# A change to a kernel

A Trainium2 kernel in raw Bass. Each change is traced through the code before it is run; then its result is given, and at the end why.

## The inputs

The reference program's inputs, by name, type and shape:

~~~text
x: float32 [2, 1024, 256]
ctx_1024: float32 [2, 77, 256]
mask_Bx1xS2_if1: int32 [2, 1, 77]
L0_attn_w_attn: float32 [256, 768]
L0_attn_b_attn: float32 [768]
L0_attn_w_proj: float32 [256, 256]
L0_attn_b_proj: float32 [256]
L0_xattn_Wq: float32 [256, 256]
L0_xattn_bq: float32 [256]
L0_xattn_Wk: float32 [256, 256]
L0_xattn_bk: float32 [256]
L0_xattn_Wv: float32 [256, 256]
L0_xattn_bv: float32 [256]
L0_xattn_Wo: float32 [256, 256]
L0_xattn_bo: float32 [256]
L0_ffn_centroids: float32 [8, 256]
L0_ffn_ln_g: float32 [8, 256]
L0_ffn_ln_b: float32 [8, 256]
L0_ffn_w1: float32 [8, 1024, 256]
L0_ffn_b1: float32 [8, 1024]
L0_ffn_w2: float32 [8, 256, 1024]
L0_ffn_b2: float32 [8, 256]
L1_attn_W_qkv: float32 [256, 3072]
L1_attn_b_qkv: float32 [3072]
L1_attn_W_out: float32 [1024, 256]
L1_attn_b_out: float32 [256]
L1_xattn_w_q: float32 [256, 256]
L1_xattn_b_q: float32 [256]
L1_xattn_w_k: float32 [256, 256]
L1_xattn_b_k: float32 [256]
L1_xattn_w_v: float32 [256, 256]
L1_xattn_b_v: float32 [256]
L1_xattn_w_o: float32 [256, 256]
L1_xattn_b_o: float32 [256]
L1_ffn_ln1_w: float32 [256]
L1_ffn_ln2_w: float32 [256]
L1_ffn_wq: float32 [256, 256]
L1_ffn_wk: float32 [256, 256]
L1_ffn_wv: float32 [256, 256]
L1_ffn_wo: float32 [256, 256]
L1_ffn_gate_w: float32 [8, 256]
L1_ffn_w1: float32 [8, 512, 256]
L1_ffn_w2: float32 [8, 256, 512]
L1_ffn_w3: float32 [8, 512, 256]
~~~

## The kernel

This version passes the check below. Parts that the changes do not touch are left out, as marked.

~~~python
import numpy as np
import concourse.bass as bass
from concourse import mybir
from contextlib import ExitStack
F32 = mybir.dt.float32
BF16 = mybir.dt.bfloat16
I32 = mybir.dt.int32
ALU = mybir.AluOpType
ACT = mybir.ActivationFunctionType
AX = mybir.AxisListType
B, S, D = 2, 1024, 256
T = B * S
P = 128
NT = T // P
KD = D // P
C = 256
NC = T // C
CT = C // P
SC = 77
HEADS = 16
E = 8
R = 256
# ... lines 23 to 52 left out
def wait(eng, sem, value):
    if not isinstance(value, int) or value > 0:
        eng.wait_ge(sem, value)
def zero_products(pe, G, bank, n):
    for _ in range(n):
        pe.matmul(bank, G["zerosb"][:, 0:P], G["zerosb"][:], start=True, stop=True)
class ResidualBias:
    def __init__(self, st, G, bias):
        self.X, self.bias = G["X"], bias
        self.rows, self.loaded = st.sb("bias", [P, 1, D]), st.sem("bias_loaded")
    def load(self, pool):
        pool.dma_start(self.rows[:, 0, :], self.bias.partition_broadcast(P)).then_inc(self.loaded, 16)
    def add(self, pool):
# ... lines 66 to 68 left out
class Stage:
# ... lines 70 to 78 left out
    def sb(self, name, shape, dt=F32):
        return self.ctx.enter_context(self.nc.sbuf_tensor(f"{self.name}_{name}", shape, dt))
    def ps(self, name, shape, dt=F32):
        return self.ctx.enter_context(self.nc.psum_tensor(f"{self.name}_{name}", shape, dt))
    def sem(self, name):
        self.sems.append(self.nc.alloc_semaphore(name=f"{self.name}_{name}"))
        return self.sems[-1]
    def block(self):
        return self.nc.Block()
class TokenWeights:
    def __init__(self, nc, G, tag, *, wo=None, wf=None, bf=None, fscale=None, wv=None, bv=None, gate=None, ln2=None,
                 rope=False):
        self.nc, self.G, self.tag, self.given = nc, G, tag, dict(wo=wo, wf=wf, bf=bf, fscale=fscale, wv=wv, bv=bv,
                                                                 gate=gate, ln2=ln2)
# ... lines 93 to 96 left out
    def __enter__(self):
        self.home = Stage(self.nc, self.tag + "w")
        sb, given = self.home.sb, self.given
# ... lines 100 to 104 left out
        def rows(name):
            w = given[name]
            return tile(name, [P, w.shape[0] // P, w.shape[1]], lambda t: t[:], w.rearrange("(k p) n -> p k n", p=P))
        def per_part(name):
# ... lines 109 to 125 left out
    def load(self, eng):
        for dst, src in self.loads:
            eng.dma_start(dst, src).then_inc(self.loaded, 16)
class ContextWeights:
# ... lines 130 to 133 left out
        sb, (ctxT, mask, layers) = self.home.sb, self.given
# ... lines 135 to 147 left out
    def load(self, eng):
        for dst, src in self.loads:
            eng.dma_start(dst, src).then_inc(self.loaded, 16)
def setup_stage(nc, G, x, context, weights):
    with Stage(nc, "init") as st:
        filled, shaped, done = st.sem("filled"), st.sem("shaped"), st.sem("done")
        mS = st.sb("maskS", [P, P])
        mT = st.sb("maskT", [P, P])
        counted = st.sem("counted")
# ... lines 157 to 163 stand in the diff
            def _(sp):
                context.load(sp)
                sp.dma_start(G["X"][:], x.rearrange("(t p) d -> p t d", p=P)).then_inc(G["x_loaded"], 16)
                weights.load(sp)
            @block.gpsimd
            def _(pool):
# ... lines 170 to 175 left out
                def select(t, view, pattern, base, mult, op, fill):
                    pool.affine_select(out=view, in_=view, compare_op=op, fill=fill, base=base,
                                       pattern=pattern, channel_multiplier=mult).then_inc(shaped, 1)
                select(None, G["ident"][:], [[-1, P]], 0, 1, ALU.not_equal, 1.0)
                select(None, mS[:], [[-1, P]], 0, 1, ALU.is_ge, NEG)
                select(None, mT[:], [[1, P]], 0, -1, ALU.is_ge, NEG)
                select(None, G["sel16"][:].rearrange("p (a r) -> p a r", r=32), [[-32, 4], [0, 32]], -16, 1,
# ... lines 183 to 189 stand in the diff
                dve.tensor_copy(G["identb"][:], G["ident"][:])
                dve.tensor_copy(G["maskS"][:], mS[:])
# ... lines 192 to 195 left out
                dve.memset(G["zerosb"][:], 0.0)
                for n, name in enumerate(whole_numbers):
# ... lines 198 to 204 stand in the diff
    v_parts = max(1, v_cols // 512)
    n_rows_units = CT * v_parts if v_cols else (CT if "gate" in has else 0)
# ... lines 207 to 214 left out
    with Stage(nc, tag) as st:
# ... lines 216 to 219 left out
        w_ld, n_loads = weights.loaded, weights.n
# ... lines 221 to 243 left out
        if HPG:
            vst = [st.sb(f"v{p}", [P, HPG // heads_group, CT, heads_group, hd + 1]) for p in range(2)]
        psY = [st.ps(f"psY{p}", [P, CT, D]) for p in range(2)]
        psX = [st.ps(f"psX{p}", [P, CT, KD, P]) for p in range(2)]
# ... lines 248 to 253 stand in the diff
        pu_ready, act_free, dve_free = st.sem("proj_ready"), st.sem("proj_free_act"), st.sem("proj_free_dve")
        keep_y = norm in ("ln_ln", "ln_rms")
# ... lines 256 to 261 left out
            z = xn if norm == "rms" else [st.sb(f"z{p}", [P, CT, D]) for p in range(2)]
# ... lines 263 to 301 left out
        def store_last(eng, which):
            if which == 0 and v_cols:
                eng.wait_ge(dve_free, NC * sum(dve_frees))
# ... lines 305 to 310 left out
        def all_stored(eng, last):
            for p in range(2):
                if NS:
                    eng.wait_ge(f_out[p], (NC // 2 - (last and p == LAST % 2)) * max(1, NS) * store_per_use)
                if v_cols:
                    eng.wait_ge(v_out[p], (NC // 2 - (last and p == LAST % 2)) * 16)
        with st.block() as block:
            @block.sync
            def _(sp):
                def step(front, back):
                    if front and attn is not None:
                        c, p, r = front
                        wait(sp, y_ready, c - 1)
                        sp.dma_start(ot[p][:], attn[:, c * C:(c + 1) * C].rearrange("(k p) t -> p k t", p=P)
                                     ).then_inc(o_ld[p], 16)
                    if not back:
                        for dst, src, sem in later_loads:
                            sp.dma_start(dst, src).then_inc(sem, 16)
# ... lines 329 to 335 stand in the diff
                    c, p, r = chunk(LAST)
                    sp.wait_ge(xn_ready if norm == "rms" else z_ready, NC)
                    sp.dma_start(rows_out[c * C:(c + 1) * C, :].rearrange("(t p) d -> p t d", p=P), z[p][:]
# ... lines 339 to 344 left out
            def _(pool):
                if rows_out is not None:
                    def step(front, back):
# ... lines 348 to 350 left out
                        pool.wait_ge(xn_ready if norm == "rms" else z_ready, c + 1)
# ... lines 352 to 354 left out
                    for p in range(2):
                        pool.wait_ge(z_out[p], (NC // 2 - p) * 16)
                    return
                if wide is not None:
# ... lines 359 to 368 left out
                    for b in range(2):
                        pool.wait_ge(fb_out[b], NC * NS // 2 * 16)
# ... lines 371 to 379 left out
            def _(pe):
# ... lines 381 to 387 left out
                def step(first, front, back):
                    if first and attn is not None:
                        c, p, r = first
                        if c == 0:
                            pe.wait_ge(w_ld, n_loads)
                        pe.wait_ge(o_ld[p], 16 * (r + 1))
                        wait(pe, y_free, c - 1)
                        for t in range(CT):
                            for k in range(kf):
                                mm = pe.matmul(psY[p][:, t, :], ot[p][:, k, t * P:(t + 1) * P], wo[:, k, :],
                                               start=(k == 0), stop=(k == kf - 1))
                        mm.then_inc(y_ready, 1)
                    if back:
                        c, p, r = back
                        if c == 0:
                            pe.wait_ge(w_ld, n_loads)
# ... lines 404 to 412 left out
                        for n, job in enumerate(jobs[:NU]):
# ... lines 414 to 416 left out
                            for k in range(KD):
                                if job[0] == "f":
                                    m = job[1]
                                    mm = pe.matmul(psP[slot][:, 0:C], wfs[:, k, m * P:(m + 1) * P], xT[p][:, k, :],
                                                   start=(k == 0), stop=(k == KD - 1))
                                elif v_cols:
                                    w = min(512, v_cols)
                                    _, t, v = job
                                    mm = pe.matmul(psP[slot][:, 0:w], xT[p][:, k, t * P:(t + 1) * P],
                                                   wvs[:, k, v * w:(v + 1) * w], start=(k == 0), stop=(k == KD - 1))
                                else:
                                    t = job[1]
                                    mm = pe.matmul(psP[slot][:, 0:E], xT[p][:, k, t * P:(t + 1) * P], wg[:, k, :],
# ... lines 430 to 441 left out
            def _(act):
# ... lines 443 to 451 left out
                def projections(middle):
# ... lines 453 to 455 left out
                    for s in range(NS):
# ... lines 457 to 473 left out
                        for i, u in enumerate(us):
# ... lines 475 to 478 left out
                            ins = act.activation(fo[b][:, i, :], psP[slot][:, 0:C], form, bias=bias)
                            if wide is None:
                                ins = act.activation(parts[b][:, i, 0, :], psP[slot][:, 0:C], form, bias=bias)
                            ins.then_inc(act_free, 1)
# ... lines 483 to 525 left out
            def _(dve):
# ... lines 527 to 529 left out
                if ln2s is not None:
                    dve.wait_ge(w_ld, n_loads)
                if x_loaded is not None:
                    dve.wait_ge(x_loaded, 16)
                dve.drain()
                def moments(src, rms):
                    for t in range(CT):
                        dve.bn_stats(stats[:, t, :], src(t))
                    dve.drain()
                    for t in range(CT):
                        ins = dve.bn_aggr(mv[:, t, :], stats[:, t, :])
                    if rms:
                        dve.drain()
                        dve.tensor_tensor(ms[:, :, 0:1], mv[:, :, 0:1], mv[:, :, 0:1], ALU.mult)
                        dve.drain()
                        ins = dve.tensor_tensor(ms[:, :, 1:2], ms[:, :, 0:1], mv[:, :, 1:2], ALU.add)
                    ins.then_inc(var_ready, 1)
                def inverse_root(c, q):
                    dve.wait_ge(sd_ready, c * passes + q + 1)
                    dve.reciprocal(rs[:], sd[:])
                    dve.drain()
                def row_of(c, t):
                    return resid[:, bass.ds(c * CT + t, 1), :].rearrange("p t d -> p (t d)")
                def first_moments(front):
                    c, p, r = front
                    if attn is not None:
                        rows = resid[:, bass.ds(c * CT, CT), :]
# ... lines 557 to 562 stand in the diff
                    inverse_root(c, 0)
                    wait(dve, turned, c - 1)
                    if norm == "rms":
# ... lines 566 to 568 left out
                    for t in range(CT):
                        if norm == "rms":
                            ins = dve.tensor_scalar(xn[p][:, t, :], row_of(c, t), rs[:, t, :], None, ALU.mult)
                        else:
                            ins = dve.tensor_scalar(xn[p][:, t, :], row_of(c, t), mv[:, t, 0:1], rs[:, t, :],
                                                    ALU.subtract, ALU.mult)
                    if norm == "ln":
                        ins.then_inc(xn_ready, 1)
                    elif norm == "rms":
                        dve.drain()
                        dve.tensor_tensor(xn[p][:], xn[p][:], ln2s[:].unsqueeze(1).broadcast_to([P, CT, D]), ALU.mult).then_inc(xn_ready, 1)
                    else:
                        ins.then_inc(kept_ready if norm == "ln_rms" else xn_ready, 1)
                        dve.drain()
                        moments(lambda t: xn[p][:, t, :], norm == "ln_rms")
                def normalise_again(front):
                    c, p, r = front
                    inverse_root(c, 1)
                    if norm == "ln_ln":
                        wait(dve, z_out[p], r * 16)
                        for t in range(CT):
                            ins = dve.tensor_scalar(z[p][:, t, :], xn[p][:, t, :],
                                                    mv[:, t, 0:1], rs[:, t, :], ALU.subtract, ALU.mult)
                        ins.then_inc(z_ready, 1)
                    else:
                        dve.wait_ge(y_kept, c + 1)
                        for t in range(CT):
                            ins = dve.tensor_scalar(xn[p][:, t, :], xn[p][:, t, :], rs[:, t, :], None, ALU.mult)
                        ins.then_inc(xn_ready, 1)
                def rotate(back):
                    c, p, r = back
                    if c == 0:
                        dve.wait_ge(w_ld, n_loads)
# ... lines 602 to 605 left out
                    dve.drain()
                    wait(dve, first_cast, c - 1)
                    dve.tensor_tensor(fo[p][:], straight[p][:], swapped[p][:], ALU.add).then_inc(rotated, 1)
                    dve.drain()
# ... lines 610 to 622 left out
                def values(middle):
                    c, p, r = middle
                    if c == 0:
                        dve.wait_ge(w_ld, n_loads)
# ... lines 627 to 633 left out
                    for t in range(CT):
                        for v in range(v_parts):
# ... lines 636 to 638 left out
                            if v_cols:
# ... lines 640 to 643 left out
                                if bvs is not None:
                                    dve.tensor_tensor(out, src, bvs[:, v * w:(v + 1) * w].rearrange(
                                        "p (g h r) -> p g h r", r=hd, h=heads_group), ALU.add).then_inc(dve_free, 1)
# ... lines 647 to 686 left out
        ready, stored, done = st.sem("ready"), st.sem("stored"), st.sem("done")
# ... lines 688 to 749 left out
    kt, sem = G["ctx_keys"][layer], G["ctx_loaded"][layer]
    loads = []
    for kind, parts in enumerate((CROSS_MAIN, CROSS_REST)):
# ... lines 753 to 762 left out
def cross_attention_stage(nc, G, tag, *, layer, q, o, masked, n_loads, bias, prefetch):
# ... lines 764 to 768 left out
    ROWS_K = [slice(64 * e, 64 * e + MAX_ROW) for e in range(2)]
    MAIN_K = [slice(64 * e, 64 * e + MAX_ROW + 2) for e in range(2)]
    REST_K = [slice(64 * e, 64 * e + CROSS_MAX) for e in range(2)]
    RING = 3
# ... lines 773 to 807 left out
        stored = [st.sem(f"stored{p}") for p in range(3)]
# ... lines 809 to 817 left out
        def load(eng, g, kind):
            for dst, src in loads_of(g, kind):
                eng.dma_start(dst, src).then_inc((main_ld, rest_ld)[kind][g % 4], 16)
# ... lines 821 to 1006 left out
def narrow_attention_stage(nc, G, tag, *, q, k, v, o, causal=False, bias=None, prefetch):
# ... lines 1008 to 1012 left out
    MAIN = [slice(64 * e, 64 * e + MAX_ROW) for e in range(2)]
    MAIN_MAX = [slice(64 * e, 64 * e + MAX_ROW + 2) for e in range(2)]
    RING = 4
    LAG = 3
    VC = hd + 1
# ... lines 1018 to 1022 left out
    NPER = len(periods)
# ... lines 1024 to 1042 left out
    whole = sum(cost(s) for s in stream(1))
# ... lines 1044 to 1047 left out
    CUT = NPOS
# ... lines 1049 to 1051 left out
        first = stream(g)[len(steps[0]) + 4:] if g == 0 else stream(g)[CUT:]
# ... lines 1053 to 1098 left out
        stored = [st.sem(f"stored{p}") for p in range(3)]
# ... lines 1100 to 1131 left out
                def load(g):
                    if g == 2:
                        sp.wait_ge(ones_set[1], 4)
                    wait(sp, pv_done, (g - 2) * NUG)
                    for which in range(2):
                        load_main(sp, g, which)
                    for which in range(2):
                        load_rest(sp, g, which)
# ... lines 1140 to 1391 left out
def wide_attention_stage(nc, G, tag, *, q, k, qb, kb, v, o, sums, bias, prefetch):
# ... lines 1393 to 1398 left out
    RING = QT
    NADD = 6
    added_at = (1, 1, 2, 3, 4, 4, 5, 6)
    with Stage(nc, tag) as st:
# ... lines 1403 to 1419 left out
        psR = st.ps("rows", [P, 2, 512])
# ... lines 1421 to 1434 left out
        stored = [st.sem(f"stored{w}") for w in range(2)]
        late_bias = ResidualBias(st, G, bias)
        with st.block() as block:
# ... lines 1438 to 1683 left out
            def _(dve):
# ... lines 1685 to 1687 left out
                dve.drain()
                dve.memset(G["tick"][:], 0.0).then_inc(set_up, 1)
                def maximum(piece, w, j):
                    g, p, r = piece
                    dve.wait_ge(s_ready, (2 * g + w) * ROWS + j + 1)
                    dve.tensor_reduce(mxw[:, j % 2, :, j // 2:j // 2 + 1], psR[:], AX.X, ALU.max).then_inc(s_free, 1)
                def join_maxima(piece, w):
                    dve.drain()
                    wait(dve, mt_ready, 2 * piece[0] + w)
                    dve.tensor_tensor(mx[:], mxw[:, 0], mxw[:, 1], ALU.max).then_inc(mx_ready, 1)
                def negate_max(piece, w):
# ... lines 1699 to 1704 left out
                    dve.drain()
                    dve.scalar_tensor_tensor(parts[:, 1, :], psR[0:ROWS, 0, 0:P], -1.0, parts[:, 0, :],
                                             ALU.mult, ALU.subtract).then_inc(mt_done, 1)
                def invert(u):
# ... lines 1709 to 1711 left out
                    dve.drain()
                    dve.reciprocal(inv[:], total[:]).then_inc(inv_done, 1)
                def normalize(u, w, r):
                    dve.wait_ge(rec_in, 16 * 2 * (u + 1))
                    wait(dve, stored[w], r * 16)
                    dve.wait_ge(o_copied, u + 1)
                    dve.tensor_tensor(on[w][:], osb[w][:], rec[:], ALU.mult).then_inc(o_done, 1)
# ... lines 1719 to 1749 left out
                two_halves_peeled(dve, n_groups, step)
def n_pieces(K):
# ... lines 1752 to 1758 stand in the diff
    NF = F // P
# ... lines 1760 to 1766 stand in the diff
        eq, cand, l2 = st.sb("eq", [P, NT, E]), st.sb("cand", [P, NT, E]), st.sb("l2", [P, NT, E])
        first = st.sb("first", [P, NT])
        oh = st.sb("onehot", [P, E, KN], BF16)
        before = st.sb("earlier", [P, 1 + E * KN])
        count_i, count = st.sb("count_i", [P, E], I32), st.sb("count", [P, E])
        base, delta = st.sb("base", [P, 1 + E]), st.sb("delta", [P, E])
        ge, owner, table = st.sb("ge", [P, NJ, E - 1]), st.sb("owner", [P, NJ]), st.sb("table", [1, NJ], I32)
        pos, posr = st.sb("pos", [P, E, KN]), st.sb("posr", [P, KN])
        pos_i, block_i, slot_i = (st.sb(n, [P, KN], I32) for n in ("pos_i", "block_i", "slot_i"))
        in_block = st.sb("in_block", [P, KN, NB], BF16)
        by_tile = st.sb("by_tile", [P, KN, 2, NB], BF16)
# ... lines 1778 to 1783 stand in the diff
        table_ready, blocks_ready = st.sem("table_ready"), st.sem("blocks_ready")
        tiles_ready, slots_ready = st.sem("tiles_ready"), st.sem("slots_ready")
        inverted, indices_ready = st.sem("inverted"), st.sem("indices_ready")
        xg = [st.sb(f"xg{p}", [P, RT, D]) for p in range(2)]
# ... lines 1788 to 1790 left out
        w2s = [st.sb(f"w2_{p}", [P, NF, D]) for p in range(2)]
        if affine:
            gb = [st.sb(f"gb{p}", [P, 2, KD]) for p in range(2)]
            b1s = [st.sb(f"b1_{p}", [P, NF]) for p in range(2)]
            b2s = [st.sb(f"b2_{p}", [P, RT, D]) for p in range(2)]
# ... lines 1796 to 1802 stand in the diff
        ld = [st.sem(f"loaded{p}") for p in range(2)]
        gb_ld = [st.sem(f"scales_loaded{p}") for p in range(2)]
        x_ld = [st.sem(f"rows_loaded{p}") for p in range(2)]
        turned, xT_ready = st.sem("turned"), st.sem("xT_ready")
# ... lines 1807 to 1817 stand in the diff
                def step(front, back):
                    if not front:
# ... lines 1820 to 1826 stand in the diff
                                         ).then_inc(gb_ld[p], 16)
                    pairs = [(w1s[p], w1)] + ([(w3s[p], w3)] if w3 is not None else []) + [(w2s[p], w2)]
                    for dst, src in pairs:
                        sp.dma_start(dst[:], src[bass.ds(e, 1), :, :].rearrange("e (k p) n -> p (e k) n", p=P)
                                     ).then_inc(ld[p], 16)
# ... lines 1832 to 1859 stand in the diff
                    p = j % 2
                    wait(pool, turned, j - 1)
                    for t in range(RT):
                        n = j * RT + t
# ... lines 1864 to 1883 stand in the diff
                flat = oh[:].rearrange("p e s -> p (e s)")
                pe.matmul(psU[0][:, 0:E * KN], G["lowerb"][:], flat, start=True, stop=True)
                pe.matmul(psU[1][:, 0:E * KN], G["onesb"][:], flat, start=True, stop=True).then_inc(counted, 1)
                pe.wait_ge(tiles_ready, 2)
                for s in range(KN):
                    if s % (KN // 2) == 0:
                        pe.wait_ge(slots_ready, s // (KN // 2) + 1)
# ... lines 1891 to 1896 stand in the diff
                    wait(pe, xT_ready, j - 1)
                    for t in range(RT):
                        for k in range(KD):
                            mm = pe.transpose(psX[p][:, t, k, :], xg[p][:, t, k * P:(k + 1) * P], G["ident"][:])
                    mm.then_inc(turned, 1)
                def step(front, back):
                    if back:
# ... lines 1904 to 1906 left out
                        for n in range(UP):
                            if not (isinstance(j, int) and j == 0 and n < 4):
                                pe.wait_ge(u_free, j * UP + n - 3)
                            ws = w1s if w3 is None or n % 2 == 0 else w3s
                            m = n if w3 is None else n // 2
                            for k in range(KD):
# ... lines 1913 to 1919 stand in the diff
                            for m in range(NF):
                                if t == 0 and (m == 0 or m > NF - 4):
# ... lines 1922 to 1928 stand in the diff
            @block.scalar
            def _(act):
                act.wait_ge(exp_in, 1)
# ... lines 1932 to 1937 stand in the diff
                        for m in range(NF if w3 is not None else 0):
                            act.wait_ge(u_ready, j * UP + 2 * m + 1)
                            if m >= 2:
                                act.wait_ge(u_free, j * UP + 2 * (m - 1))
                            act.activation(gate[:, m % 2, :], psU[2 * m % 4][:, 0:R], ACT.Silu).then_inc(gated, 1)
                    if front:
                        j, p, r = front
# ... lines 1945 to 1951 stand in the diff
                                ins = act.activation(dst, psX[p][:, :, k, :], ACT.Identity, scale=gb[p][:, 0, k:k + 1],
                                                     bias=gb[p][:, 1, k:k + 1])
                            else:
                                ins = act.activation(dst, psX[p][:, :, k, :], ACT.Copy)
                        ins.then_inc(xT_ready, 1)
                two_halves_odd(act, NJ, step)
            @block.vector
            def _(dve):
                def op(ins):
                    dve.drain()
                def signal(sem):
                    dve.memset(G["tick"][:], 0.0).then_inc(sem, 1)
# ... lines 1964 to 1979 left out
                dve.drain()
# ... lines 1981 to 1986 left out
                dve.wait_ge(counted, 1)
# ... lines 1988 to 2014 left out
                for half in range(2):
                    some = slice(half * KN // 2, (half + 1) * KN // 2)
                    dve.tensor_tensor(in_slot[:, some, :], G["count"][:].unsqueeze(1).broadcast_to([P, KN // 2, P]),
                                      slot_i[:, some].unsqueeze(2).broadcast_to([P, KN // 2, P]), ALU.is_equal
                                      ).then_inc(slots_ready, 1)
                dve.wait_ge(exp_out, 1)
                op(dve.tensor_scalar(first[:], ex[:], 1.0, None, ALU.add))
# ... lines 2022 to 2027 stand in the diff
                op(dve.scalar_tensor_tensor(spare[:], token[:], 0.0, G["spare"][:, K - 1, 0:NB], ALU.is_equal, ALU.mult))
# ... lines 2029 to 2035 stand in the diff
                    j, p, r = back
                    if w3 is None:
# ... lines 2038 to 2043 left out
                    else:
                        for m in range(NF):
                            dve.wait_ge(gated, j * NF + m + 1)
# ... lines 2047 to 2069 stand in the diff
    K16 = nc.dram_tensor("k16_scratch", (3, B, D, S), BF16, kind="Internal").ap()
    V16 = nc.dram_tensor("v16_scratch", (HEADS // 4, 2 * B, P, 4, 4 * 17), F32, kind="Internal").ap()
    QKW = nc.dram_tensor("qk_wide_scratch", (2048, T), F32, kind="Internal").ap()
    QKB = nc.dram_tensor("qk_wide_bf16_scratch", (2048, T), BF16, kind="Internal").ap()
    VW = nc.dram_tensor("vw_scratch", (HEADS // 2, P, NT, 2 * 65), F32, kind="Internal").ap()
    CK = [nc.dram_tensor(f"ctx_k_scratch{i}", (3, D, B * SC), BF16, kind="Internal").ap() for i in range(2)]
    CM = nc.dram_tensor("mask_scratch", (1, HEADS // 2 * B * SC), BF16, kind="Internal").ap()
    OA = nc.dram_tensor("attn_scratch", (D, T), F32, kind="Internal").ap()
# ... lines 2078 to 2084 stand in the diff
    with Stage(nc, "g") as g:
        for name in ("X", "Y"):
# ... lines 2087 to 2092 stand in the diff
        G["tiles"], G["starts"] = g.sb("tiles", [P, 2 * NT]), g.sb("starts", [P, n_pieces(2)])
        G["spare"], G["zeros"] = g.sb("spare", [P, 2, n_pieces(2) * R // P]), g.sb("zeros", [P, 2 * NT * E])
        G["zerosb"] = g.sb("zerosb", [P, 512], BF16)
# ... lines 2096 to 2100 left out
        G["weights_loaded"] = {tag: g.sem(f"weights_loaded_{tag}") for tag in ("c", "t0", "t1", "t2", "t3", "t4", "t5", "t6")}
# ... lines 2102 to 2104 left out
        with weights("t0", wf=A["wf0"], bf=A["bf0"], wv=A["wv0"], bv=A["bv0"], rope=True) as w:
# ... lines 2106 to 2109 left out
            token_stage(nc, G, "t0", w, x_loaded=G["x_loaded"], norm="ln", resid=G["X"], units=units(Q16, K16), outs=V16,
                        later_loads=ctx[0] + ctx[1])
        with weights("t1", wo=A["wo0"], wf=A["wq1"], bf=A["bq1"]) as w:
            narrow_attention_stage(nc, G, "a0", causal=True, bias=A["bo0"], prefetch=w, **a16)
            token_stage(nc, G, "t1", w, norm="ln", attn=OA, resid=G["X"], units=units(Q16))
# ... lines 2115 to 2125 stand in the diff
                                 sums=SW, bias=A["bo3"], prefetch=w)
            token_stage(nc, G, "t4", w, norm="ln", attn=OW, resid=G["X"], units=units(Q16))
        with weights("t5", wo=A["wo4"], wf=A["wf5"], fscale=A["ln1"], wv=A["wv5"]) as w:
            cross_attention_stage(nc, G, "a4", layer=1, q=Q16, o=OA, masked=False, n_loads=16 * len(ctx[1]), bias=A["bo4"],
                                  prefetch=w)
# ... lines 2131 to 2138 stand in the diff
    per_part = lambda v: c(v.reshape(-1, P).T)
    swap = np.arange(D) ^ 1
# ... lines 2141 to 2183 left out
def kernel(**inputs):
    import concourse.bacc as bacc
    from concourse.bass_utils import run_bass_kernel_spmd
    nc = bacc.Bacc("TRN2", target_bir_lowering=False, num_devices=1)
    arrays, args = {}, {}
# ... lines 2189 to 2195 stand in the diff
~~~

## The check

Each version is built for the chip and then run in the instruction-level simulator with its race detector on. The run must end, and the outputs must be finite and agree with the reference within bounds. A version can fail by a data race, a semaphore race, a deadlock, NaN or inf, wrong values, a read of memory that it has not written, or a refusal by the build. The simulator fills memory that was never written with NaN and refuses most reads of bytes that still belong to an earlier tile.

## Change 1, to the kernel above

~~~diff
--- before.py
+++ after.py
@@ -157,7 +157,7 @@
         NB = [n_pieces(k) * R // P for k in (1, 2)]
         whole_numbers = {"expert": ([[0, NT], [1, E]], -E, 0), "count": ([[1, P]], 0, 0), "part": ([[0, 1]], 0, 1),
                          "tiles": ([[P, 2 * NT]], P, 0), "starts": ([[R, n_pieces(2)]], 0, 0),
-                         "spare": ([[T, 2], [P, NB[1]]], T + P, 1)}
+                         "spare": ([[T, 2], [0, NB[1] // 2], [P, 2]], T + P, 1)}
         ints = {name: st.sb(f"{name}_i", list(G[name].shape), I32) for name in whole_numbers}
         with st.block() as block:
             @block.sync
@@ -183,7 +183,8 @@
                        ALU.not_equal, 1.0)
                 select(None, G["lower"][:], [[1, P]], 0, -1, ALU.is_gt, 0.0)
                 for name, (pattern, first, per_part) in whole_numbers.items():
-                    pool.iota(ints[name][:], pattern=pattern, base=first, channel_multiplier=per_part).then_inc(counted, 1)
+                    whole = ints[name][:].rearrange("p k (n t) -> p k n t", t=2) if name == "spare" else ints[name][:]
+                    pool.iota(whole, pattern=pattern, base=first, channel_multiplier=per_part).then_inc(counted, 1)
             @block.vector
             def _(dve):
                 dve.wait_ge(shaped, 5)
@@ -198,7 +199,8 @@
                     dve.wait_ge(counted, n + 1)
                     dve.tensor_copy(G[name][:], ints[name][:])
 def token_stage(nc, G, tag, weights, *, norm, attn=None, resid=None, units=(), wide=None, heads_group=4, hd=16, outs=None,
-                wide_b=None, x_loaded=None, rows_out=None, later_loads=()):
+                wide_b=None, x_loaded=None, rows_out=None, later_loads=(),
+                sums=None, rows_loaded=None):
     has, kf, v_cols, rope = weights.has, weights.kf, weights.v_cols, weights.rope
     n_units = len(units)
     n_rot = n_units if rope else 0
@@ -248,6 +250,7 @@
         psP = [st.ps(f"psP{p}", [P, 512]) for p in range(RP)]
         o_ld = [st.sem(f"attn_loaded{p}") for p in range(2)]
         last_out, last_parts = st.sem("last_stored"), st.sem("last_parts_ready")
+        x_stored = st.sem("x_stored")
         y_ready, y_free = st.sem("y_ready"), st.sem("y_free")
         var_ready, sd_ready = st.sem("var_ready"), st.sem("sd_ready")
         xn_ready, turned, xT_ready = st.sem("xn_ready"), st.sem("turned"), st.sem("xT_ready")
@@ -329,7 +332,15 @@
                     elif wide is not None:
                         store_sets(sp, back)
                         store_values(sp, back)
+                    elif sums is not None:
+                        c, p, r = back
+                        sp.wait_ge(y_free, c + 1)
+                        for first in (c * C, T)[:1 + (c == 0)]:
+                            sp.dma_start(sums[first:first + C, :].rearrange("(t p) d -> p t d", p=P),
+                                         G["X"][:, c * CT:(c + 1) * CT, :]).then_inc(x_stored, 16)
                 in_halves(step)
+                if sums is not None:
+                    sp.wait_ge(x_stored, 16 * (NC + 1))
                 if wide is not None:
                     all_stored(sp, False)
                 elif rows_out is not None:
@@ -557,6 +568,8 @@
                         dve.wait_ge(y_ready, c + 1)
                         dve.tensor_tensor(rows, psY[p][:], rows, ALU.add).then_inc(y_free, 1)
                         dve.drain()
+                    if rows_loaded is not None:
+                        dve.wait_ge(rows_loaded[c], 16)
                     moments(lambda t: row_of(c, t), norm == "rms")
                 def normalise(front):
                     c, p, r = front
@@ -1752,7 +1765,8 @@
     n = K * T // R + E - 1
     assert n % 2
     return n
-def moe_stage(nc, G, tag, K, rows, results, *, F, w1, w2, w3=None, b1=None, b2=None, g=None, b=None, out=None, prefetch=None):
+def moe_stage(nc, G, tag, K, rows, sums, table_of_weights, *, F, w1, w2, w3=None, b1=None, b2=None, g=None, b=None, reload=None,
+              prefetch=None):
     NJ = n_pieces(K)
     NB = NJ * R // P
     KN = K * NT
@@ -1760,7 +1774,6 @@
     RT = R // P
     UP = NF * (2 if w3 is not None else 1)
     affine = g is not None
-    QUARTER = NT // 4
     with Stage(nc, tag) as st:
         lg = G["logits"]
         top = st.sb("top", [P, K, NT])
@@ -1778,6 +1791,13 @@
         in_slot = st.sb("in_slot", [P, KN, P], BF16)
         token, spare = st.sb("token", [P, NB]), st.sb("spare", [P, NB])
         to, fro = st.sb("to", [P, NB], I32), st.sb("fro", [P, NB], I32)
+        onto, beyond = st.sb("onto", [P, NB], I32), st.sb("beyond", [P, NB], I32)
+        row_of, column_of, weight_at = (st.sb(n, [P, NB], I32) for n in ("row_of", "column_of", "weight_at"))
+        of_slot = [st.sb(f"of_slot{p}", [P, RT]) for p in range(2)]
+        weight_ready, table_stored = st.sem("weight_ready"), st.sem("table_stored")
+        slot_weights_ready = st.sem("slot_weights_ready")
+        w_ld = [st.sem(f"slot_weights_loaded{p}") for p in range(2)]
+        y_added = st.sem("y_added")
         ex, weight = st.sb("ex", [P, NT]), st.sb("weight", [P, K, NT])
         oh_ready, counted = st.sem("oh_ready"), st.sem("counted")
         exp_in, exp_out = st.sem("exp_in"), st.sem("exp_out")
@@ -1796,7 +1816,7 @@
         gate = st.sb("gated", [P, 2, R])
         h = [st.sb(f"h{p}", [P, NF, R]) for p in range(2)]
         yo = [st.sb(f"y{p}", [P, RT, D]) for p in range(2)]
-        got = st.sb("got", [P, K, NT, D])
+        biased = st.sb("biased", [P, RT, D]) if affine else None
         psX = [st.ps(f"psX{p}", [P, RT, KD, P]) for p in range(2)]
         psU = [st.ps(f"psU{i}", [P, 512]) for i in range(4)]
         psD = [st.ps(f"psD{p}", [P, RT, D]) for p in range(2)]
@@ -1807,11 +1827,8 @@
         u_ready, u_free, gated = st.sem("up_ready"), st.sem("up_free"), st.sem("gate_ready")
         d_ready, y_ready = st.sem("down_ready"), st.sem("y_ready")
         stored = [st.sem(f"stored{p}") for p in range(2)]
-        fetched = [st.sem(f"fetched{q}") for q in range(4)]
-        ready, sent = st.sem("ready"), st.sem("sent")
         n_ld = 16 * (3 + RT if affine else 3)
         uses = [(NJ + 1) // 2, NJ // 2]
-        X = G["X"]
         with st.block() as block:
             @block.sync
             def _(sp):
@@ -1820,7 +1837,7 @@
                         return
                     j, p, r = front
                     e = sp.value_load(table[0:1, bass.ds(j, 1)], min_val=0, max_val=E - 1)
-                    wait(sp, d_ready, j - 1)
+                    wait(sp, d_ready, RT * (j - 1))
                     if affine:
                         for i, src in enumerate((g, b)):
                             sp.dma_start(gb[p][:, i, :], src[bass.ds(e, 1), :, :].rearrange("e p k -> p (e k)")
@@ -1832,28 +1849,20 @@
                     if affine:
                         sp.dma_start(b1s[p][:], b1[bass.ds(e, 1), :, :].rearrange("e p k -> p (e k)")
                                      ).then_inc(ld[p], 16)
-                        wait(sp, y_ready, j - 1)
+                        wait(sp, y_ready, RT * (j - 1))
                         for t in range(RT):
                             sp.dma_start(b2s[p][:, t, :], b2[bass.ds(e, 1), :].broadcast_to([P, D])
                                          ).then_inc(ld[p], 16)
-                if prefetch:
-                    prefetch.load(sp)
+                    if prefetch and isinstance(j, int) and j == 2:
+                        prefetch.load(sp)
                 sp.wait_ge(table_ready, 1)
                 two_halves_odd(sp, NJ, step)
                 for p in range(2):
                     sp.wait_ge(stored[p], 16 * RT * uses[p])
-                for q in range(4):
-                    for k in range(K):
-                        at = (k * NT + q * QUARTER) * P
-                        sp.dma_start(got[:, k, q * QUARTER:(q + 1) * QUARTER, :],
-                                     results[at:at + QUARTER * P, :].rearrange("(t p) d -> p t d", p=P)
-                                     ).then_inc(fetched[q], 16)
-                if out is not None:
-                    for t in range(0, NT, 2):
-                        sp.wait_ge(ready, t + 2)
-                        sp.dma_start(out[t * P:(t + 2) * P, :].rearrange("(t p) d -> p t d", p=P), X[:, t:t + 2, :]
-                                     ).then_inc(sent, 16)
-                    sp.wait_ge(sent, 16 * NT // 2)
+                if reload is not None:
+                    for c in range(NC):
+                        sp.dma_start(G["X"][:, c * CT:(c + 1) * CT, :],
+                                     sums[c * C:(c + 1) * C, :].rearrange("(t p) d -> p t d", p=P)).then_inc(reload[c], 16)
             @block.gpsimd
             def _(pool):
                 def gather(j):
@@ -1864,20 +1873,38 @@
                         pool.indirect_dma_start(xg[p][:, t, :], None, rows,
                                                 bass.IndirectOffsetOnAxis(ap=fro[:, n:n + 1], axis=0)
                                                 ).then_inc(x_ld[p], 16)
+                def gather_weights(j):
+                    p = j % 2
+                    for t in range(RT):
+                        n = j * RT + t
+                        pool.indirect_dma_start(of_slot[p][:, t:t + 1], None, table_of_weights[0:P * KN, :],
+                                                bass.IndirectOffsetOnAxis(ap=weight_at[:, n:n + 1], axis=0)
+                                                ).then_inc(w_ld[p], 16)
                 def scatter(j):
                     p = j % 2
-                    pool.wait_ge(y_ready, j + 1)
+                    if j:
+                        pool.wait_ge(stored[1 - p], 16 * RT * ((j - 1) // 2 + 1))
+                    else:
+                        pool.wait_ge(y_added, 16)
                     for t in range(RT):
+                        pool.wait_ge(y_ready, RT * j + t + 1)
                         n = j * RT + t
-                        pool.indirect_dma_start(results, bass.IndirectOffsetOnAxis(ap=to[:, n:n + 1], axis=0),
-                                                yo[p][:, t, :], None).then_inc(stored[p], 16)
+                        pool.indirect_dma_start(sums, bass.IndirectOffsetOnAxis(ap=onto[:, n:n + 1], axis=0),
+                                                yo[p][:, t, :], None, compute_op=ALU.add).then_inc(stored[p], 16)
+                pool.dma_start(sums[0:T, :].rearrange("(t p) d -> p t d", p=P), G["Y"][:], accum_op=ALU.add).then_inc(y_added, 16)
                 pool.wait_ge(indices_ready, 1)
                 gather(0)
                 gather(1)
+                pool.wait_ge(slot_weights_ready, 1)
+                pool.wait_ge(table_stored, 16)
+                gather_weights(0)
+                gather_weights(1)
                 for j in range(NJ):
                     if j + 2 < NJ:
                         gather(j + 2)
                     scatter(j)
+                    if j + 2 < NJ:
+                        gather_weights(j + 2)
             @block.tensor
             def _(pe):
                 pe.wait_ge(oh_ready, 1)
@@ -1891,6 +1918,7 @@
                     mm = pe.matmul(psU[2][:, 0:2 * NB], in_slot[:, s, :], by_tile[:, s].rearrange("p a n -> p (a n)"),
                                    start=s == 0, stop=s == KN - 1)
                 mm.then_inc(inverted, 1)
+                zero_products(pe, G, psU[3][:], 20)
                 def turn(front):
                     j, p, r = front
                     pe.wait_ge(x_ld[p], 16 * RT * (r + 1))
@@ -1913,7 +1941,7 @@
                                 mm = pe.matmul(psU[n % 4][:, 0:R], ws[p][:, k, m * P:(m + 1) * P], xT[p][:, k, :],
                                                start=(k == 0), stop=(k == KD - 1))
                             mm.then_inc(u_ready, 1)
-                        wait(pe, y_ready, j - 1)
+                        wait(pe, y_ready, RT * (j - 1))
                         for t in range(RT):
                             if t == 1 and front:
                                 turn(front)
@@ -1922,7 +1950,7 @@
                                     pe.wait_ge(u_free, j * UP + max(m + 1, NF - 3) * (UP // NF))
                                 mm = pe.matmul(psD[p][:, t, :], h[p][:, m, t * P:(t + 1) * P], w2s[p][:, m, :],
                                                start=(m == 0), stop=(m == NF - 1))
-                        mm.then_inc(d_ready, 1)
+                            mm.then_inc(d_ready, 1)
                     else:
                         turn(front)
                 two_halves_odd(pe, NJ, step)
@@ -1932,6 +1960,9 @@
                 act.activation(ex[:], first[:], ACT.Exp).then_inc(exp_out, 1)
                 act.wait_ge(blocks_ready, 1)
                 act.activation(by_tile[:, :, 1, :], in_block[:], ACT.Copy, scale=G["part"][:, 0:1]).then_inc(tiles_ready, 1)
+                act.wait_ge(weight_ready, 1)
+                act.dma_start(table_of_weights[0:P * KN, :].rearrange("(p s) a -> p (s a)", p=P),
+                              weight[:].rearrange("p k t -> p (k t)")).then_inc(table_stored, 16)
                 def step(front, back):
                     if back:
                         j, p, r = back
@@ -1945,7 +1976,7 @@
                         if affine:
                             act.wait_ge(gb_ld[p], 32 * (r + 1))
                         act.wait_ge(turned, j + 1)
-                        wait(act, d_ready, j - 1)
+                        wait(act, d_ready, RT * (j - 1))
                         for k in range(KD):
                             dst = xT[p][:, k, :].rearrange("p (t q) -> p t q", q=P)
                             if affine:
@@ -2022,6 +2053,7 @@
                 op(dve.reciprocal(weight[:, 0, :], first[:]))
                 if K == 2:
                     op(dve.tensor_tensor(weight[:, 1, :], ex[:], weight[:, 0, :], ALU.mult))
+                signal(weight_ready)
                 dve.wait_ge(inverted, 1)
                 op(dve.tensor_copy(spare[:], psU[2][:, NB:2 * NB]))
                 op(dve.tensor_tensor(token[:], psU[2][:, 0:NB], spare[:], ALU.add))
@@ -2029,7 +2061,13 @@
                 op(dve.scalar_tensor_tensor(to[:], token[:], -float(P), spare[:], ALU.add, ALU.add))
                 op(dve.tensor_scalar(fro[:], to[:], T - 1, None, ALU.bitwise_and))
                 signal(indices_ready)
-                op(dve.tensor_tensor(X[:], X[:], G["Y"][:], ALU.add))
+                dve.tensor_scalar(row_of[:], to[:], P - 1, KN.bit_length() - 1, ALU.bitwise_and, ALU.logical_shift_left)
+                dve.tensor_scalar(column_of[:], to[:], P.bit_length() - 1, KN - 1, ALU.logical_shift_right, ALU.bitwise_and)
+                dve.tensor_scalar(beyond[:], to[:], K * T, K - 1, ALU.bitwise_and, ALU.logical_shift_right)
+                dve.drain()
+                dve.tensor_tensor(weight_at[:], row_of[:], column_of[:], ALU.add)
+                op(dve.tensor_tensor(onto[:], fro[:], beyond[:], ALU.add))
+                signal(slot_weights_ready)
                 def step(front, back):
                     if not back:
                         return
@@ -2047,23 +2085,17 @@
                             dve.wait_ge(u_ready, j * UP + 2 * m + 2)
                             dve.tensor_tensor(h[p][:, m, :], psU[(2 * m + 1) % 4][:, 0:R], gate[:, m % 2, :],
                                               ALU.mult).then_inc(u_free, 2)
-                    dve.wait_ge(d_ready, j + 1)
                     wait(dve, stored[p], 16 * RT * r)
-                    if affine:
-                        dve.tensor_tensor(yo[p][:], psD[p][:], b2s[p][:], ALU.add).then_inc(y_ready, 1)
-                    else:
-                        dve.tensor_copy(yo[p][:], psD[p][:]).then_inc(y_ready, 1)
+                    dve.wait_ge(w_ld[p], 16 * RT * (r + 1))
+                    for t in range(RT):
+                        dve.wait_ge(d_ready, RT * j + t + 1)
+                        rows_of_t = psD[p][:, t, :]
+                        if affine:
+                            dve.tensor_tensor(biased[:, t, :], psD[p][:, t, :], b2s[p][:, t, :], ALU.add)
+                            dve.drain()
+                            rows_of_t = biased[:, t, :]
+                        dve.tensor_scalar(yo[p][:, t, :], rows_of_t, of_slot[p][:, t:t + 1], None, ALU.mult).then_inc(y_ready, 1)
                 two_halves_odd(dve, NJ, step)
-                dve.drain()
-                for q in range(4):
-                    dve.wait_ge(fetched[q], 16 * K)
-                    for k in range(K):
-                        for t in range(q * QUARTER, (q + 1) * QUARTER):
-                            ins = dve.scalar_tensor_tensor(X[:, t, :], got[:, k, t, :], weight[:, k, t:t + 1],
-                                                           X[:, t, :], ALU.mult, ALU.add)
-                            if k == K - 1:
-                                ins.then_inc(ready, 1)
-                        dve.drain()
 def decoder(nc, A, out):
     G = {"cos": A["cos"], "sin": A["sin"]}
     Q16 = nc.dram_tensor("q16_scratch", (3, B, D, S), BF16, kind="Internal").ap()
@@ -2078,7 +2110,8 @@
     SW = nc.dram_tensor("sums_wide_scratch", (2, 2, 4, 512), F32, kind="Internal").ap()
     OW = nc.dram_tensor("attn_wide_scratch", (1024, T), F32, kind="Internal").ap()
     ZD = nc.dram_tensor("rows_scratch", (T, D), F32, kind="Internal").ap()
-    RE = nc.dram_tensor("results_scratch", (2 * T + n_pieces(2) * R, D), F32, kind="Internal").ap()
+    SE = nc.dram_tensor("sums_scratch", (T + R, D), F32, kind="Internal").ap()
+    WT = nc.dram_tensor("slot_weights_scratch", (2 * T, 1), F32, kind="Internal").ap()
     def units(*scratches):
         return [scr[:, :, m * P:(m + 1) * P, :] for scr in scratches for m in range(KD)]
     a16 = dict(q=Q16, k=K16, v=V16, o=OA)
@@ -2087,6 +2120,7 @@
             G[name] = g.sb(name, [P, NT, D])
         G["ident"], G["lower"], G["ones"], G["sel16"] = (g.sb(n, [P, P]) for n in ("ident", "lower", "ones", "sel16"))
         G["x_loaded"] = g.sem("x_loaded")
+        rows_loaded = [g.sem(f"rows_loaded{c}") for c in range(NC)]
         G["identb"], G["maskS"], G["maskT"] = (g.sb(n, [P, P], BF16) for n in ("identb", "maskSb", "maskTb"))
         G["lowerb"], G["onesb"] = g.sb("lowerb", [P, P], BF16), g.sb("onesb", [P, P], BF16)
         G["expert"], G["count"], G["part"] = g.sb("expert", [P, NT, E]), g.sb("count", [P, P]), g.sb("part", [P, 1])
@@ -2115,11 +2149,11 @@
         with weights("t2", wo=A["wo1"], gate=A["cent"]) as w:
             cross_attention_stage(nc, G, "a1", layer=0, q=Q16, o=OA, masked=True, n_loads=16 * len(ctx[0]), bias=A["bo1"],
                                   prefetch=w)
-            token_stage(nc, G, "t2", w, norm="ln_ln", attn=OA, resid=G["X"], rows_out=ZD)
+            token_stage(nc, G, "t2", w, norm="ln_ln", attn=OA, resid=G["X"], rows_out=ZD, sums=SE)
         with weights("t3", wf=A["wf3"], bf=A["bf3"], wv=A["wv3"], bv=A["bv3"]) as w:
-            moe_stage(nc, G, "e2", 1, ZD, RE, F=1024, w1=A["w1_2"], w2=A["w2_2"], b1=A["b1_2"], b2=A["b2_2"],
-                      g=A["g_2"], b=A["b_2"], prefetch=w)
-            token_stage(nc, G, "t3", w, norm="ln", resid=G["X"], units=[None] * 16, wide=QKW, wide_b=QKB, outs=VW,
+            moe_stage(nc, G, "e2", 1, ZD, SE, WT, F=1024, w1=A["w1_2"], w2=A["w2_2"], b1=A["b1_2"], b2=A["b2_2"],
+                      g=A["g_2"], b=A["b_2"], reload=rows_loaded, prefetch=w)
+            token_stage(nc, G, "t3", w, rows_loaded=rows_loaded, norm="ln", resid=G["X"], units=[None] * 16, wide=QKW, wide_b=QKB, outs=VW,
                         heads_group=2, hd=64)
         with weights("t4", wo=A["wo3"], wf=A["wq4"], bf=A["bq4"]) as w:
             wide_attention_stage(nc, G, "a3", q=QKW[0:1024], k=QKW[1024:2048], qb=QKB[0:1024], kb=QKB[1024:2048], v=VW, o=OW,
@@ -2131,8 +2165,8 @@
             token_stage(nc, G, "t5", w, norm="ln_rms", attn=OA, resid=G["X"], units=units(Q16, K16), outs=V16)
         with weights("t6", wo=A["wo5"], ln2=A["ln2"], gate=A["gate"]) as w:
             narrow_attention_stage(nc, G, "a5", prefetch=w, **a16)
-            token_stage(nc, G, "t6", w, norm="rms", attn=OA, resid=G["Y"], rows_out=ZD)
-        moe_stage(nc, G, "e6", 2, ZD, RE, F=512, w1=A["w1_6"], w3=A["w3_6"], w2=A["w2_6"], out=out)
+            token_stage(nc, G, "t6", w, norm="rms", attn=OA, resid=G["Y"], rows_out=ZD, sums=out)
+        moe_stage(nc, G, "e6", 2, ZD, out, WT, F=512, w1=A["w1_6"], w3=A["w3_6"], w2=A["w2_6"])
 def layout(inputs):
     a = {k: np.asarray(v) for k, v in inputs.items()}
     c = np.ascontiguousarray
@@ -2189,7 +2223,7 @@
     for name, a in layout(inputs).items():
         arrays[f"in_{name}"] = a
         args[name] = nc.dram_tensor(f"in_{name}", a.shape, mybir.dt.from_np(a.dtype), kind="ExternalInput").ap()
-    out = nc.dram_tensor("out", (T, D), F32, kind="ExternalOutput").ap()
+    out = nc.dram_tensor("out", (T + R, D), F32, kind="ExternalOutput").ap()
     decoder(nc, args, out)
     r = run_bass_kernel_spmd(nc, [arrays], core_ids=[0])
-    return r.results[0]["out"].reshape(B, S, D)
+    return r.results[0]["out"][0:T].reshape(B, S, D)
~~~

### Trace

1. The hunks in order:
- Setup: the "spare" iota pattern becomes `[[T, 2], [0, NB[1] // 2], [P, 2]]`, with a 4-D view.
- `token_stage`: `sums` and `rows_loaded` arguments, semaphore `x_stored`, SP stores of `G["X"]` to `sums`, and a DVE wait on `rows_loaded[c]`.
- `moe_stage`, buffers: `got`, `fetched`, `ready` and `sent` go; index tiles `onto`, `beyond`, `row_of`, `column_of`, `weight_at`, weights `of_slot`, `biased` and new semaphores come.
- SP: `d_ready` and `y_ready` counts scale by RT, the prefetch moves to `j == 2`, and `reload` DMAs appear.
- Pool: `gather_weights`, accumulating scatter, and accumulation of Y into `sums`.
- PE: 20 zero products on `psU[3]`, and `d_ready` is raised once per `t`.
- ACT: stores `weight` to `table_of_weights`.
- DVE: index arithmetic, and a per-`t` drain of `psD[p]` with scaling.
- Decoder: SE and WT replace RE, and `out` has T + R rows.

2. Spare numbering. n_pieces(1) = 8 + 7 = 15 and n_pieces(2) = 16 + 7 = 23, so NB is 30 and 46. The pattern counts 2 * 23 * 2 = 92, the size of `[2, 46]`. Do spare slots collide inside one piece? For K = 1 an empty slot gets `to` = 2048 + 128 * (n % 2) + p. `fro` is its low 11 bits, `beyond` is 2048, and `onto` lies in 2048..2303. For K = 2, `to` starts at 4096 and `beyond` is 4096 >> 1 = 2048, the same range. The 256 rows of a piece are distinct and lie within T + R = 2304.

3. Weight index. For KN = 16 the shift is 4; for KN = 32 it is 5. Token p of column s gives p * KN + s, matching the "(p s) a" store. A spare has column 0 or 1, in range. `dve.drain()` precedes both adds, and `op` drains before `signal(slot_weights_ready)`. Values stay far below 2^24, so the fp32 ALU is exact.

4. Initialisation of `sums`. `for first in (c * C, T)[:1 + (c == 0)]` writes 8 chunks plus rows 2048..2303, nine DMAs; `sp.wait_ge(x_stored, 16 * (NC + 1))` is 144. Each store waits for `y_free` at c + 1, which the DVE add raises. Every row that an accumulate reads has therefore been written. For t6 the add goes into Y while X is stored, and `pool.dma_start(sums[0:T, :]..., accum_op=ALU.add)` then adds Y, so the total is X + Y.

5. Scatter order. Can two accumulates on one row overlap? For j = 0 there is a wait on `y_added` 16. For j = 1 it is `stored[0]` >= 32; for j = 2 it is `stored[1]` >= 32; for j = 14 it is `stored[1]` >= 32 * 7 = 224, the full count of pieces 1..13. Only the two DMAs of one piece overlap. A piece's owner is one expert, so a token appears there once. The Trainium skill's warning about lost accumulates is met by these waits.

6. Weights. `gather_weights(0)` waits for `table_stored` 16, the full increment of the ACT DMA, which itself waits for `weight_ready` after a drain. `of_slot[p]` is refilled by `gather_weights(j + 2)` after `scatter(j)` waited for `y_ready` at 2j + 2, the last multiply that reads it. Closed.

7. Counts. `wait(sp, d_ready, RT * (j - 1))` at j = 2 needs 2, all of piece 0. At j = 14 it needs 26, all of piece 12. PE's `y_ready` wait and ACT's `d_ready` wait follow the same count. The prefetch needs a step with integer j = 2 inside `two_halves_odd`; that helper is left out, as is `in_stages`, which must give an integer c for `rows_loaded[c]`. Neither can be decided here.

8. `zero_products(pe, G, psU[3][:], 20)` uses a 512-column bf16 operand into one 512-word bank. The following up-projection writes of `psU[3]` are PE instructions too, and matmuls complete in program order. No printed reader falls between.

9. Down products. `psD = [st.ps(f"psD{p}", [P, RT, D]) ...]` is 2 * 256 * 4 = 2048 bytes per partition, exactly one bank holding both `t` halves. Formerly `mm.then_inc(d_ready, 1)` stood after the loop over `t`; now it is inside. Piece j = 0: after the t = 0 chain of NF = 8 matmuls, `d_ready` becomes 1. PE then runs `turn(front)`, with four transposes into `psX`, and writes `psD[0][:, 1, :]` with eight more matmuls.

10. Can DVE touch that bank meanwhile? It executes `dve.wait_ge(d_ready, RT * j + t + 1)`, which is 1 for t = 0. It then reads `psD[p][:, 0, :]`, in e2 by the `tensor_tensor` with `b2s` and in e6 directly by `tensor_scalar`. Does any line keep PE's t = 1 matmuls behind that read? PE's `wait(pe, y_ready, RT * (j - 1))` stands before the loop and concerns piece j - 2. The printed `u_free` wait applies only at `t == 0`. The `turn` wait is on `x_ld`, which concerns gathered rows. DVE waits for `stored[p]` and `w_ld[p]`, neither raised by the t = 1 matmuls.

11. The columns are disjoint, 0..255 against 256..511, but all 128 partitions of one bank are involved. The Trainium skill's PSUM page states that a TensorE write and a VectorE read on one bank and quadrant collide even at disjoint columns, and that the hardware does not arbitrate. The same holds for middle piece 7 (`d_ready` 15 against the writes before 16) and last piece 14 of e2 (29 against 30); with no `front` there, the matmuls follow at once.

12. `biased` is drained between write and read. `reload[c]` follows both final `stored` waits, and t3 waits for 16 per chunk before `moments`. These hold.

13. Weighing: the index arithmetic, accumulates and counts close on printed lines. The unseen loop helpers remain a smaller doubt. The early `d_ready` leaves PE writes and DVE reads of one `psD` bank unordered from piece 0 of e2, on every schedule. The forecast is a PSUM bank conflict.

Verdict before the run: it fails with a data race (chance of passing: 13 in 100).

### Result

The version failed with a data race.

~~~text
PsumBankConflict: PSUM bank conflict (core 0): DVE READ(e2_psD0) and the earlier PE WRITE(e2_psD0) both use PSUM bank 6, partitions 0-31, and nothing orders them: the earlier instruction is PE instruction #3857 and engine DVE is only synchronized with PE instructions through #3845.
Prior Instruction I-9635 :  PE Matmult out=[dt.float32@e2_psD0_set+256:[[512, 128], [1, 256]]] in=[dt.float32@e2_w2_0_set+1792:[[2048, 128], [1, 256]], dt.float32@e2_h0_set+1920:[[2048, 128], [1, 128]]] start_tensor_calc=False stop_tensor_calc=True tile_size=(128, 128) tile_position=(0, 0)  update:S[e2_down_ready]++1
Current Instruction I-10083 : DVE TensorTensor wait:S[e2_down_ready]>=1 out=[dt.float32@e2_biased_set:[[512, 128], [1, 256]]] in=[dt.float32@e2_psD0_set:[[512, 128], [1, 256]], dt.float32@e2_b2_0_set:[[512, 128], [1, 256]]] op=AluOpType.add 
~~~

## Trying a fix

Steps 9 to 11 found it: PE #3857 ends piece 0's t = 1 chain, at e2_psD0+256, twelve instructions (four transposes, eight matmuls) past #3845, the t = 0 signal. One bank per t, with PE awaiting piece j - 1, keeps the half-by-half drain.

~~~diff
--- before.py
+++ after.py
@@ -1820,5 +1820,5 @@
         psX = [st.ps(f"psX{p}", [P, RT, KD, P]) for p in range(2)]
         psU = [st.ps(f"psU{i}", [P, 512]) for i in range(4)]
-        psD = [st.ps(f"psD{p}", [P, RT, D]) for p in range(2)]
+        psD = [st.ps(f"psD{t}", [P, 2, D]) for t in range(RT)]
         ld = [st.sem(f"loaded{p}") for p in range(2)]
         gb_ld = [st.sem(f"scales_loaded{p}") for p in range(2)]
@@ -1942,5 +1942,5 @@
                                                start=(k == 0), stop=(k == KD - 1))
                             mm.then_inc(u_ready, 1)
-                        wait(pe, y_ready, RT * (j - 1))
+                        wait(pe, y_ready, RT * j)
                         for t in range(RT):
                             if t == 1 and front:
@@ -1949,5 +1949,5 @@
                                 if t == 0 and (m == 0 or m > NF - 4):
                                     pe.wait_ge(u_free, j * UP + max(m + 1, NF - 3) * (UP // NF))
-                                mm = pe.matmul(psD[p][:, t, :], h[p][:, m, t * P:(t + 1) * P], w2s[p][:, m, :],
+                                mm = pe.matmul(psD[t][:, p, :], h[p][:, m, t * P:(t + 1) * P], w2s[p][:, m, :],
                                                start=(m == 0), stop=(m == NF - 1))
                             mm.then_inc(d_ready, 1)
@@ -2090,7 +2090,7 @@
                     for t in range(RT):
                         dve.wait_ge(d_ready, RT * j + t + 1)
-                        rows_of_t = psD[p][:, t, :]
+                        rows_of_t = psD[t][:, p, :]
                         if affine:
-                            dve.tensor_tensor(biased[:, t, :], psD[p][:, t, :], b2s[p][:, t, :], ALU.add)
+                            dve.tensor_tensor(biased[:, t, :], psD[t][:, p, :], b2s[p][:, t, :], ALU.add)
                             dve.drain()
                             rows_of_t = biased[:, t, :]
~~~

DVE reads psD[0] while PE writes psD[1]; the next write to either bank waits for y_ready at RT * j, after both reads of piece j - 1. PSUM stays at eight banks, 2 + 4 + 2. The stricter wait closes no cycle: those reads need only the previous piece's products, older scatters and issued weight gathers. What remains is a hidden second fault, likely in the prefetch at j == 2 or the loop helpers. Chance of passing: 77 in 100.

The patched version passed the check.

The pass confirms that the conflict reported in e2 is gone and that the checker finds none in e6; the patched version was not run on a chip. The patch cures the fault and keeps the half-by-half drain. It gives up separate banks for successive pieces: the line before the t = 0 refill now also waits for the previous t = 1 read. In e6 the printed `u_free` wait at `t == 0` already put the refill after that read, because DVE raises `u_free` for piece j later in its program. The forecast's "need only" omits `b2s[p]`, which the affine add reads; its load waits on older reads. That no cycle closes also rests on left-out lines, among them `two_halves_odd` and DVE's branch for `w3 is None`; the pass bears it out for the checker.

## Why change 1 failed

The deciding rule comes from the Trainium skill's PSUM page: engines are kept apart per bank and quadrant, and disjoint columns do not separate them. Before the change, one `d_ready` increment after both halves and DVE's wait for `j + 1` protected the bank. On a chip the harm comes when the accesses overlap in time: the page reports `PSUM_COLLISION` and wrong data in the colliding read.

The trace in hindsight. Steps 9 to 11 decided it: the shared 2048-byte bank, the increment per `t`, and the missing wait on PE.

Step 10 is false in "The `turn` wait is on `x_ld`": `turn` also has `wait(pe, xT_ready, j - 1)`. ACT raises that semaphore, and the count concerns earlier pieces' `xT` writes, so it does not follow DVE's read of the current `psD` half. The finding stands.

These numbers recount correctly: 144, 224 (on `stored[1]`, the seven odd pieces from 1 to 13), 26, 15 against 16, 29 against 30. Step 7 left the `two_halves_odd` and `in_stages` doubts open because those helpers are left out. The patched version's pass settles them for the checker. Step 5's claim that a token appears once per piece rests partly on left-out index lines.

To carry over. When a completion semaphore is split so that a consumer may start on part of a PSUM tensor, check whether the producer's next part lies in the same bank and 32-partition quadrant with nothing to order it after the read; disjoint columns do not separate two engines there.
